# A change to a kernel

A Trainium2 kernel in raw Bass. Each change is traced through the code before it is run; then its result is given, and at the end why.

## The inputs

From the reference program:

~~~python
kernel_name = 'mk_macaron_d2_jaxref_r4_8c5c6d'
~~~

The reference program's inputs, by name, type and shape:

~~~text
L0_attn_x: float32 [8, 512, 256]
L0_attn_wq: float32 [256, 256]
L0_attn_wk: float32 [256, 256]
L0_attn_wv: float32 [256, 256]
L0_attn_in_proj_w: float32 [768, 256]
L0_attn_in_proj_b: float32 [768]
L0_attn_out_w: float32 [256, 256]
L0_attn_out_b: float32 [256]
L0_ffn_Wg: float32 [256, 8]
L0_ffn_W1: float32 [8, 256, 1024]
L0_ffn_b1: float32 [8, 1024]
L0_ffn_W2: float32 [8, 1024, 256]
L0_ffn_b2: float32 [8, 256]
L1_attn_w_q: float32 [16, 256, 64]
L1_attn_w_k: float32 [16, 256, 64]
L1_attn_w_v: float32 [16, 256, 64]
L1_attn_w_o: float32 [1024, 256]
L1_ffn_gate_w: float32 [16, 256]
L1_ffn_w1: float32 [16, 256, 128]
L1_ffn_w2: float32 [16, 128, 256]
L1_ffn_w3: float32 [16, 256, 128]
L1_ffn_ws1: float32 [256, 256]
L1_ffn_ws2: float32 [256, 256]
L1_ffn_ws3: float32 [256, 256]
~~~

## The kernel

This version passes the check below. Parts that the changes do not touch are left out, as marked.

~~~python
import concourse.bass as bass
from concourse import mybir
from contextlib import ExitStack
import numpy as np
F32 = mybir.dt.float32
F32R = mybir.dt.float32r
BF16 = mybir.dt.bfloat16
I32 = mybir.dt.int32
ALU = mybir.AluOpType
ACT = mybir.ActivationFunctionType
AX = mybir.AxisListType
ds = bass.ds
P = 128
TOK, D = 4096, 256
NT = TOK // P
KC = D // P
# ... lines 17 to 19 left out
BATCH, SEQ = 8, 512
# ... lines 21 to 26 left out
ROW = D + E0
C_ID, C_BLK, C_TRI, C_POW, C_IOTA, C_PART, C_TILE, C_END = 0, 128, 256, 384, 416, 544, 545, 577
# ... lines 29 to 49 left out
        last = dve.bn_stats(stats[:, t], xs[:, t])
# ... lines 51 to 67 left out
class Pools:
# ... lines 69 to 71 left out
        self.packs, self.at = 0, self.PACK
        ctx.enter_context(nc.cleanup_on_exit())
    def sb(self, name, shape, dt=F32):
        words = int(np.prod(shape[1:]))
        if words > self.SMALL or dt not in (F32, I32) or shape[0] != P:
            return self.ctx.enter_context(self.nc.sbuf_tensor(f"{self.tag}_{name}", shape, dt))
        if self.at + words > self.PACK:
            self.pack = self.ctx.enter_context(self.nc.sbuf_tensor(f"{self.tag}_small{self.packs}", [P, self.PACK], F32))
            self.packs, self.at = self.packs + 1, 0
        part = self.pack[:, self.at:self.at + words]
        self.at += words
        if dt != F32:
            part = part.bitcast(dt)
        dims = "abcd"[:len(shape) - 1]
        if len(dims) > 1:
            part = part.rearrange(f"p ({' '.join(dims)}) -> p {' '.join(dims)}", **dict(zip(dims, shape[1:])))
        return part
    def ps(self, name, shape, dt=F32):
        return self.ctx.enter_context(self.nc.psum_tensor(f"{self.tag}_{name}", shape, dt))
    def sem(self, name):
        return self.nc.alloc_semaphore(name=f"{self.tag}_{name}")
def ffn0_route(nc, tag, x_in, x_out, rows, wg, const, idx):
    with ExitStack() as ctx:
        pool = Pools(nc, ctx, tag)
        sb, ps, sem = pool.sb, pool.ps, pool.sem
# ... lines 97 to 144 left out
        ident = const[:, C_ID:C_ID + P]
        same_expert = const[:, C_BLK:C_BLK + P]
        before = const[:, C_TRI:C_TRI + P]
        block = ctx.enter_context(nc.Block())
# ... lines 149 to 195 left out
        def _(pe):
# ... lines 197 to 222 left out
            pe.transpose(sm[0:1, 0:P], top[:, 0:1], ident).then_inc(pe_done, 1)
# ... lines 224 to 231 left out
            pe.matmul(sm[:, 2:4], same_expert, tot2[:], start=True, stop=True, skip_group_check=True).then_inc(pe_done, 1)
# ... lines 233 to 338 left out
def ffn0_experts(nc, tag, rows, x_out, w1, b1, w2, b2, const, idx):
    with ExitStack() as ctx:
        pool = Pools(nc, ctx, tag)
        sb, ps, sem = pool.sb, pool.ps, pool.sem
# ... lines 343 to 357 left out
        t_ps = ps("t_ps", [P, 2, 512])
# ... lines 359 to 369 left out
        ident = const[:, C_ID:C_ID + P]
        block = ctx.enter_context(nc.Block())
# ... lines 372 to 420 left out
        def _(pe):
            def transposes(e):
                pe.wait_ge(gathered, (e + 1) * (16 * CC))
                for j in range(CC // 2):
                    if j >= 2:
                        pe.wait_ge(x_lo_done, e * (CC // 2) + (j - 1))
                    for c in range(2):
                        for k in range(KC):
                            last = pe.transpose(t_ps[:, j % 2, (k * 2 + c) * P:(k * 2 + c + 1) * P],
                                                xg[:, 2 * j + c, k * P:(k + 1) * P], ident)
                    last.then_inc(t_ready, 1)
            def up(e, b, n):
# ... lines 433 to 438 left out
                for k in range(KC):
                    cols = slice(g * GTOK, (g + 1) * GTOK)
# ... lines 441 to 443 left out
            def down(e, b, n):
# ... lines 445 to 448 left out
                for t in range(GT):
                    cols = slice(t * P, (t + 1) * P)
# ... lines 451 to 467 left out
        @block.scalar
        def _(act):
            def split_w(e, b, n):
# ... lines 471 to 474 left out
                cols = slice(n * WP, (n + 1) * WP)
                act.activation(w_hi[:, b, cols], raw[:, b, cols], ACT.Copy).then_inc(w_hi_done, 1)
            def split_x(e):
                for j in range(CC // 2):
                    act.wait_ge(t_ready, e * (CC // 2) + (j + 1))
                    act.activation(x_hi[:, :, j * 2 * P:(j + 1) * 2 * P], t_ps[:, j % 2].rearrange("p (k c) -> p k c", k=KC),
# ... lines 481 to 515 left out
        @block.vector
        def _(dve):
            def split_w(e, b, n):
                dve.wait_ge(w_hi_done, e * N + (n + 1))
                cols = slice(n * WP, (n + 1) * WP)
                dve.tensor_tensor(w_lo[:, b, cols], raw[:, b, cols], w_hi[:, b, cols].bitcast(F32), ALU.subtract).then_inc(w_lo_done, 1)
            def split_x(e, b):
                dve.wait_ge(gathered, (e + 1) * (16 * CC))
                dve.tensor_copy(gates[:, b], xg_gate(e, b)).then_inc(gates_done, 1)
                for j in range(CC // 2):
                    dve.wait_ge(x_hi_done, e * (CC // 2) + (j + 1))
                    cols = slice(j * 2 * P, (j + 1) * 2 * P)
                    dve.tensor_tensor(x_lo[:, :, cols], t_ps[:, j % 2].rearrange("p (k c) -> p k c", k=KC),
# ... lines 529 to 563 left out
def moe(nc, tag, x_in, x_out, gate_w, w1, w3, w2, const):
    with ExitStack() as ctx:
        pool = Pools(nc, ctx, tag)
        sb, ps, sem = pool.sb, pool.ps, pool.sem
# ... lines 568 to 596 left out
        ident = const[:, C_ID:C_ID + P]
        block = ctx.enter_context(nc.Block())
        t_ps = [h1_ps, h3_ps]
        lg_ps = o_ps[:].rearrange("p b t d -> p (b t d)")[:, 0:NT * E1].rearrange("p (t e) -> p t e", e=E1)
        def w_of(part, b, which, k):
            c = (which * KC + k) * INTER
            return part[:, b, c:c + INTER]
        def w2_of(part, b):
            return part[:, b, 2 * KC * INTER:UCOL]
        def loads_of(u, b):
            return 48 * (u // 2 + 1) if isinstance(u, int) else u * 24 + (24 if b else 48)
        @block.sync
        def _(sp):
            def weights(u, b):
                for n, w in enumerate((w1, w3)):
# ... lines 612 to 627 left out
        @block.tensor
        def _(pe):
            def transposes(g):
# ... lines 631 to 633 left out
                for t in range(GT):
                    for k in range(KC):
                        last = pe.transpose(t_ps[k][:, g % 2, t * P:(t + 1) * P], xn[:, g % 2, t, k * P:(k + 1) * P], ident)
# ... lines 637 to 651 left out
            def up(b, g, first):
# ... lines 653 to 656 left out
                for which, out in ((0, h1_ps), (1, h3_ps)):
                    for k in range(KC):
                        cols = slice(g * GTOK, (g + 1) * GTOK)
# ... lines 660 to 662 left out
            def down(b, g, first):
# ... lines 664 to 669 left out
                for t in range(GT):
                    cols = slice(t * P, (t + 1) * P)
# ... lines 672 to 687 left out
        @block.scalar
        def _(act):
# ... lines 690 to 697 left out
            for g in range(NG):
                act.wait_ge(t_ready, g + 1)
                cols = slice(g * GTOK, (g + 1) * GTOK)
                for k in range(KC):
                    last = act.activation(x_hi[:, k, cols], t_ps[k][:, g % 2], ACT.Copy)
# ... lines 703 to 727 left out
        @block.vector
        def _(dve):
# ... lines 730 to 745 left out
            for g in range(NG):
# ... lines 747 to 749 left out
                cols = slice(g * GTOK, (g + 1) * GTOK)
                for k in range(KC):
                    last = dve.tensor_tensor(x_lo[:, k, cols], t_ps[k][:, g % 2], x_hi[:, k, cols].bitcast(F32), ALU.subtract)
# ... lines 753 to 830 left out
H0, DK0 = 16, 16
QT = SEQ // P
QUADS = H0 // 4
STEPS = 2 * QT
LEAD = STEPS + 3
RINGS = 3
def attention0(nc, tag, x_in, x_out, wq, wk, wv, wqi, wki, wvi, b_in, b_row, wo, rope, mask, const):
    SCALE = DK0 ** -0.5
    with ExitStack() as ctx:
        pool = Pools(nc, ctx, tag)
        sb, ps, sem = pool.sb, pool.ps, pool.sem
        WC = KC * D
        NW = 7
        w_hi, w_lo = sb("w_hi", [P, NW, WC], F32R), sb("w_lo", [P, NW, WC], F32R)
# ... lines 845 to 851 stand in the diff
        mean, var, rstd, tmp = (sb(n, [P, GT]) for n in ("mean", "var", "rstd", "tmp"))
        half = sb("half", [P, GT], I32)
        x_hi, x_lo = sb("x_hi", [P, KC, SEQ], F32R), sb("x_lo", [P, KC, SEQ], F32R)
        turn = sb("turn", [P, 4, SEQ])
        r_f, r_hi, r_lo = sb("r_f", [P, KC, SEQ]), sb("r_hi", [P, KC, SEQ], F32R), sb("r_lo", [P, KC, SEQ], F32R)
        c_hi = [sb(f"{n}_hi", [P, 2, KC, SEQ], F32R) for n in "qk"]
        c_lo = [sb(f"{n}_lo", [P, 2, KC, SEQ], F32R) for n in "qk"]
        stacked = [sb(f"{n}_all", [P, QUADS, 2, SEQ], F32R) for n in "qk"]
        v = sb("v", [P, 2, QT, H0, 2 * DK0])
# ... lines 861 to 868 left out
        s_ps, t_ps, z_ps, m_ps = (ps(n, [P, banks, 512]) for n, banks in (("s_ps", 2), ("t_ps", 2), ("z_ps", 1), ("m_ps", RINGS)))
        w_in, c_in, wh_done, wl_done, c_done = sem("w_in"), sem("c_in"), sem("wh_done"), sem("wl_done"), sem("c_done")
# ... lines 871 to 873 left out
        m_ready, m_done = sem("m_ready"), [sem(f"m_done{n}") for n in range(RINGS)]
        r_f_ready, r_hi_done, r_lo_done, gp_own = sem("r_f_ready"), sem("r_hi_done"), sem("r_lo_done"), sem("gp_own")
        c_hi_done = [sem("q_hi_done"), sem("k_hi_done")]
        s_ready, mx_ready, nm_ready = sem("s_ready"), sem("mx_ready"), sem("nm_ready")
        st_ready, p_ready, pv_ready, zf_ready = (sem(n) for n in ("st_ready", "p_ready", "pv_ready", "zf_ready"))
        z_hi_done, stored = sem("z_hi_done"), sem("stored")
        xv = x_in.rearrange("(b t p) d -> b p t d", t=GT, p=P)
# ... lines 881 to 892 stand in the diff
                            ("k2", (13, 14)), ("v1", (15, 16)), ("v2", (21, 23))):
            for m, s in enumerate(steps):
# ... lines 895 to 902 stand in the diff
            return job[0] in ("x", "q1", "k1", "q2", "k2", "v1", "v2") or (job[0] in ("sq", "sk") and job[1] >= 2) or job == ("n", 3)
        LAST = [job for job in ORDER if not is_next(job)]
        assert len(ORDER) % RINGS == 0
        def use(job, b):
            if b is None:
                return BEFORE.index(job)
            if b == 0:
                return len(BEFORE) + FIRST.index(job)
            n = len(BEFORE) + len(FIRST) + (b - 1) * len(ORDER)
            if b < BATCH - 1:
                return n + ORDER.index(job)
            return n + (LAST.index(job) if b == BATCH - 1 else len(LAST) - len(ORDER) + AFTER.index(job))
# ... lines 915 to 925 left out
        def wait_made(eng, job, b):
            eng.wait_ge(m_ready, ready(job, b))
# ... lines 928 to 943 left out
        def jobs_at(s, first, last_one):
            return [job for job in JOBS[s] if not (first and job in AFTER) and not (last_one and is_next(job))]
        @block.sync
        def _(sp):
            sp.dma_start(xs[:], xv[0]).then_inc(xs_in, 16)
            for n, w in enumerate((wq, wk, wv, wqi, wki, wvi, wo)):
                sp.dma_start(raw[:, n].rearrange("p (k c) -> p k c", k=KC), w.rearrange("(k p) c -> p k c", p=P)).then_inc(w_in, 16)
            sp.dma_start(given, mask).then_inc(c_in, 16)
# ... lines 952 to 971 left out
        @block.tensor
        def _(pe):
            def take(job, b):
                if earlier(uses_before(job, b)):
                    pe.wait_ge(m_done[bank(job, b)], uses_before(job, b))
                return m_ps[:, bank(job, b)]
            def do(job, b, buf):
# ... lines 979 to 992 stand in the diff
                    for qt in range(QT):
                        last = pe.transpose(out[:, qt * P:(qt + 1) * P], nm_wide[:, qt].bitcast(F32), ident)
                elif kind == "zt":
                    pe.wait_ge(zf_ready, b * QUADS + m)
                    out = take(job, b)
                    for qt in range(QT):
                        last = pe.transpose(out[:, qt * P:(qt + 1) * P], zf[:, (m + 1) % 2, qt * P:(qt + 1) * P], ident)
                elif kind == "zT":
                    if m == 0:
                        wait_taken(pe, ("zt", 0), b)
                    out = take(job, b)
                    for t in range(2):
                        for k in range(KC):
                            c = (t * KC + k) * P
                            last = pe.transpose(out[:, c:c + P], z[:, 2 * m + t, k * P:(k + 1) * P], ident)
                elif kind == "o":
                    wait_taken(pe, ("zT", m), b)
                    out = take(job, b)
# ... lines 1011 to 1015 left out
                elif kind == "x":
                    if m == 0:
                        pe.wait_ge(xn_ready, batch + 1)
                    out = take(job, b)
                    for t in range(GT):
                        last = pe.transpose(out[:, t * P:(t + 1) * P], xn[:, t, m * P:(m + 1) * P], ident)
                elif kind == "v2":
                    if m == 0:
                        pe.wait_ge(r_lo_done, batch * 3 + 3)
                    out = take(job, b)
                    for t in range(2):
                        cols = slice((2 * m + t) * P, (2 * m + t + 1) * P)
# ... lines 1028 to 1030 left out
                else:
                    n = "qkv".index(kind[0])
# ... lines 1033 to 1037 left out
                    out = take(job, b)
                    for k in range(KC):
                        c = k * D + m * P
                        last = mm3(pe, out, w_hi[:, w, c:c + P], w_lo[:, w, c:c + P], hi[:, k], lo[:, k], k == 0, k == KC - 1)
                last.then_inc(m_ready, 1)
# ... lines 1043 to 1056 stand in the diff
                    pe.wait_ge(p_ready, unit)
                kt, a = j // 2, j % 2
                width = SEQ - kt * P
                for h in range(2):
                    rows = slice(64 * h, 64 * h + 64)
# ... lines 1062 to 1072 stand in the diff
                if kt == 0 and earlier(quad):
                    pe.wait_ge(zf_ready, quad)
                for g in range(4):
                    last = pe.matmul(z_ps[32 * g:32 * g + 32, 0, kt * P:SEQ], v[:, buf, kt, 4 * o + g],
                                     pt[:, kt % 2, g // 2, g % 2, 0:SEQ - kt * P], start=(kt == 0), stop=(kt == QT - 1),
                                     skip_group_check=True)
                last.then_inc(pv_ready, 1)
            def batch(b, buf, first, last_one):
# ... lines 1081 to 1088 stand in the diff
                        if not (last_one and ahead >= QUADS * STEPS):
                            if ahead % STEPS < 2:
                                for kind in ("sq", "sk"):
                                    wait_taken(pe, (kind, o, ahead % STEPS), b)
                            scores(quad * STEPS + (j + LEAD), ahead // STEPS % QUADS, ahead % STEPS)
                        shifted(quad * STEPS + j, o, j)
                        if j % 2 and j >= 3:
# ... lines 1096 to 1101 stand in the diff
            pe.wait_ge(c_done, 3)
            for job in BEFORE[:-1]:
                if job == ("q2", 0):
                    pe.wait_ge(wl_done, 3)
                do(job, None, 0)
            for unit in range(LEAD):
                if unit % STEPS < 2:
                    for kind in ("sq", "sk"):
                        wait_taken(pe, (kind, 2 + unit // STEPS, unit % STEPS), None)
                scores(unit, unit // STEPS, unit % STEPS)
            do(("n", 3), None, 0)
            wait_taken(pe, ("n", 3), None)
            for m in range(2):
                wait_taken(pe, ("v2", m), None)
            over_batches(pe, batch)
            values(BATCH * QUADS - 1, QUADS - 1, QT - 1, 1)
            for job in AFTER:
                do(job, BATCH, 0)
        @block.scalar
        def _(act):
            def copy(out, in_, done, **more):
                act.activation(out, in_, ACT.Copy, **more).then_inc(done, 1)
            def exp(quad, o, j):
                kt, a = j // 2, j % 2
                act.wait_ge(st_ready, quad * STEPS + (j + 1))
# ... lines 1127 to 1130 left out
                act.activation(pt[:, kt % 2, a, :, 0:width], t_ps[:, :, 0:width], ACT.Exp).then_inc(p_ready, 1)
            def high(kind, batch, b):
                n = batch * 3 + "qkv".index(kind)
                act.wait_ge(r_f_ready, n + 1)
                if kind == "q":
                    if b is not None:
                        wait_made(act, ("v2", 1), None if isinstance(b, int) and b == 0 else b - 1)
                else:
                    wait_made(act, ("q2" if kind == "k" else "k2", 1), b)
                copy(r_hi[:], r_f[:], r_hi_done)
            def do(job, b, buf):
                kind, m = job[0], job[1]
                if kind in ("sq", "sk"):
                    wait_made(act, job, b)
                    if b is not None and not (isinstance(b, int) and b * QUADS + m < 2):
                        act.wait_ge(st_ready, b * (QUADS * STEPS) + (m - 1) * STEPS)
                    copy(stacked["qk".index(kind[1])][:, (m + 2) % QUADS, job[2]], m_ps[:, bank(job, b)], m_done[bank(job, b)])
                elif kind == "n":
                    wait_made(act, job, b)
                    if b is not None and not (isinstance(b, int) and b * QUADS + m < 1):
                        act.wait_ge(st_ready, b * (QUADS * STEPS) + m * STEPS)
                    copy(nm_rows[:, (m + 1) % 2], m_ps[:, bank(job, b)], m_done[bank(job, b)])
                elif kind == "zT":
                    wait_made(act, job, b)
                    if not isinstance(b, int) or b > 1:
                        wait_made(act, ("o", 1), b - 1)
                    copy(z_hi[:, m], m_ps[:, bank(job, b)], z_hi_done)
                elif kind == "x":
                    wait_made(act, job, b)
                    if b is not None:
                        wait_made(act, ("v1", 1), None if isinstance(b, int) and b == 0 else b - 1)
                    copy(x_hi[:, m], m_ps[:, bank(job, b)], x_hi_done)
                elif kind in ("q2", "k2"):
                    n = "qk".index(kind[0])
                    wait_made(act, job, b)
                    if b is not None and (not isinstance(b, int) or b > 0):
                        wait_made(act, ("zt", 2), b - 1)
                    act.activation(c_hi[n][:, buf, m], m_ps[:, bank(job, b)], ACT.Identity,
                                   bias=bias[:, n, m:m + 1]).then_inc(c_hi_done[n], 1)
            def values_out(quad, o, b):
# ... lines 1171 to 1173 left out
                        wait_made(act, ("zt", o - 2), b)
                elif not isinstance(b, int) or b > 0:
                    wait_made(act, ("zt", o + 2), b - 1)
                copy(zf[:, (o + 1) % 2], z_ps[:, 0], zf_ready)
            def batch(b, buf, first, last_one):
# ... lines 1179 to 1197 stand in the diff
            copy(w_hi[:, 4:NW], raw[:, 4:NW], wh_done)
            for job in BEFORE[:-1]:
                if job == ("q2", 0):
                    act.wait_ge(bias_ready, 1)
                    high("q", 0, None)
                if job == ("k2", 0):
                    high("k", 0, None)
                if job == ("v2", 0):
                    high("v", 0, None)
                do(job, None, 0)
            do(("n", 3), None, 0)
            over_batches(act, batch)
            values_out(BATCH * QUADS - 1, 0, BATCH)
            for job in AFTER:
                do(job, BATCH, 0)
        @block.gpsimd
        def _(gp):
            def rotate(kind, batch, b):
                n = batch * 3 + "qkv".index(kind)
# ... lines 1217 to 1221 left out
                gp.tensor_tensor(r_f[:, 0], turn[:, 0], turn[:, 1], ALU.add).then_inc(gp_own, 1)
                gp.tensor_tensor(r_f[:, 1], turn[:, 2], turn[:, 3], ALU.subtract).then_inc(r_f_ready, 1)
            def low(kind, batch, b):
                n = batch * 3 + "qkv".index(kind)
                gp.wait_ge(r_hi_done, n + 1)
                gp.tensor_tensor(r_lo[:], r_f[:], r_hi[:].bitcast(F32), ALU.subtract).then_inc(r_lo_done, 1)
            def batch(b, buf, first, last_one):
                if not last_one:
# ... lines 1230 to 1238 left out
        @block.vector
        def _(dve):
# ... lines 1241 to 1273 left out
            def next_norm(s, b):
# ... lines 1275 to 1280 left out
                    better_root()
                if s == 22:
                    better_root()
                    better_root()
                if s == 24:
                    normalise(0, 2, b)
# ... lines 1287 to 1293 stand in the diff
                dve.tensor_reduce(nm[:, o % 2, qt, 2 * a:2 * a + 2], s_ps[:, :, 0:(qt + 1) * P], AX.X, ALU.max,
                                  negate=True).then_inc(mx_ready, 1)
            def maxima_out(quad, par, b, before):
                dve.wait_ge(mx_ready, quad * STEPS + STEPS)
                if before is not None:
# ... lines 1299 to 1303 left out
            def do(job, b, buf):
# ... lines 1305 to 1309 left out
                elif kind in ("q1", "k1", "v1"):
                    n = batch * 3 + "qkv".index(kind[0])
# ... lines 1312 to 1314 left out
                    dve.tensor_tensor(turn[:, 2 * m], m_ps[:, bank(job, b)], cos[:], ALU.mult)
                    dve.tensor_tensor(turn[:, 3 - 2 * m], m_ps[:, bank(job, b)], sin[:], ALU.mult).then_inc(m_done[bank(job, b)], 1)
                elif kind in ("q2", "k2"):
                    n = "qk".index(kind[0])
                    dve.wait_ge(c_hi_done[n], batch * 2 + (m + 1))
                    dve.scalar_tensor_tensor(c_lo[n][:, buf, m], m_ps[:, bank(job, b)], bias[:, n, m:m + 1],
                                             c_hi[n][:, buf, m].bitcast(F32), ALU.add, ALU.subtract).then_inc(m_done[bank(job, b)], 1)
                elif kind == "v2":
                    wait_made(dve, job, b)
                    if b is not None and earlier(b):
                        dve.wait_ge(pv_ready, b * (QUADS * QT))
                    row = rows_b[:, 0].rearrange("p (o h i) -> p o h i", o=1, i=DK0).to_broadcast([P, 2, H0, DK0])
                    dve.tensor_tensor(v[:, buf, 2 * m:2 * m + 2, :, 0:DK0],
                                      m_ps[:, bank(job, b)].rearrange("p (t h i) -> p t h i", t=2, i=DK0), row,
                                      ALU.add).then_inc(m_done[bank(job, b)], 1)
                elif kind == "zt":
# ... lines 1331 to 1335 left out
                    st.link(dve.reciprocal(inv[:, m % 2], each[:, :, :, DK0]))
                    c = (m - 1) % QUADS * 4 * DK0
                    dve.tensor_tensor(z[:, :, c:c + 4 * DK0].rearrange("p t (g i) -> p t g i", g=4), each[:, :, :, 0:DK0],
                                      inv[:, m % 2].unsqueeze(3).to_broadcast([P, QT, 4, DK0]), ALU.mult).then_inc(m_done[bank(job, b)], 1)
# ... lines 1340 to 1342 left out
                elif kind == "o":
# ... lines 1344 to 1347 left out
                    rows = slice(2 * m, 2 * m + 2)
                    dve.tensor_tensor(y[:, rows], m_ps[:, bank(job, b)].rearrange("p (t d) -> p t d", t=2), x_res[:, rows],
                                      ALU.add).then_inc(m_done[bank(job, b)], 1)
            def batch(b, buf, first, last_one):
                for o in range(QUADS):
# ... lines 1353 to 1366 stand in the diff
            dve.memset(v[:, :, :, :, DK0:DK0 + 1], 1.0)
            dve.memset(nm_wide[:].bitcast(F32), 0.0)
            tile_stats(0)
            moments()
            first_root()
# ... lines 1372 to 1381 left out
            dve.wait_ge(c_done, 3)
            dve.wait_ge(bias_ready, 1)
            for job in BEFORE:
                do(job, None, 0)
# ... lines 1386 to 1392 left out
            for unit in range(LEAD):
                maximum(unit, unit // STEPS, unit // STEPS, unit % STEPS)
                if unit == STEPS - 1:
# ... lines 1396 to 1408 left out
            for job in AFTER:
                do(job, BATCH, 0)
H1, DK1 = 16, 64
PAIRS = H1 // 2
def attention1(nc, tag, x_in, x_out, wq, wk, wv, wo, const):
    SCALE = DK1 ** -0.5
    with ExitStack() as ctx:
        pool = Pools(nc, ctx, tag)
        sb, ps, sem = pool.sb, pool.ps, pool.sem
# ... lines 1418 to 1429 left out
        sums, inv = sb("sums", [P, 2, 2 * QT]), sb("inv", [P, 2, 2 * QT])
# ... lines 1431 to 1435 left out
        s_ps, t_ps, z_ps, m_ps = (ps(n, [P, banks, 512]) for n, banks in (("s_ps", 4), ("t_ps", 2), ("z_ps", 1), ("m_ps", 1)))
# ... lines 1437 to 1440 left out
        m_ready, m_done = sem("m_ready"), sem("m_done")
# ... lines 1442 to 1448 left out
        ident = const[:, C_ID:C_ID + P]
        raw = pt[:].rearrange("p a b c d -> p (a b c d)").rearrange("p (n c) -> p n c", n=4)
        block = ctx.enter_context(nc.Block())
        def job_at(pr, s):
            if s < 2:
                return "qk"[s], (pr + 1) % PAIRS
# ... lines 1455 to 1461 left out
        ORDER = []
        for pr in range(PAIRS):
            for s in range(QT):
                if (pr, s) == (2, 0):
                    ORDER.append("o1")
                if job_at(pr, s):
                    ORDER.append((pr, s))
                if (pr, s) == (1, 3):
                    ORDER.append("o0")
        BEFORE = ["x0", "x1", "q", "k", "v0", "v1"]
        def number(place, b):
            if b is None:
                return BEFORE.index(place)
            if isinstance(b, int) and b == BATCH:
                return len(BEFORE) + BATCH * len(ORDER) - 2 - len(BEFORE) + ("o0", "o1").index(place)
            at = ORDER.index(place)
            if isinstance(b, int) and b == 0:
                return len(BEFORE) + at - sum(ORDER.index(o) < at for o in ("o0", "o1"))
            return b * len(ORDER) + (len(BEFORE) + at - 2)
        def skipped(pr, s, last_one):
            return last_one and (pr == 7 or (pr == 6 and s >= 2))
        def bank_of(s):
            return (s % 2) * 2
        @block.sync
        def _(sp):
            views = [w.rearrange("(k p) c -> p k c", p=P) for w in (wq, wk, wv, wo)]
            sp.dma_start(xs[:], xv[0]).then_inc(xs_in, 16)
            for n, view in enumerate(views):
# ... lines 1490 to 1500 left out
        @block.tensor
        def _(pe):
            def take(place, b):
                n = number(place, b)
                if not isinstance(n, int) or n > 0:
                    pe.wait_ge(m_done, n)
            def turn_x(k, place, b, batch):
                if k == 0:
                    pe.wait_ge(xn_ready, batch + 1)
                take(place, b)
                for t in range(GT):
                    last = pe.transpose(m_ps[:, t * P:(t + 1) * P], xn[:, t, k * P:(k + 1) * P], ident)
                last.then_inc(m_ready, 1)
            def project(kind, pr, place, b):
                which = "qk".index(kind)
                take(place, b)
# ... lines 1517 to 1520 left out
                last.then_inc(m_ready, 1)
            def project_v(hf, t, place, b):
                take(place, b)
# ... lines 1524 to 1527 left out
                last.then_inc(m_ready, 1)
            def scores(pair, s, buf):
# ... lines 1530 to 1532 left out
                cols, bank = slice(s * P, (s + 1) * P), bank_of(s)
                passes = ((q_hi, k_hi), (q_hi, k_lo), (q_lo, k_hi))
                for n, (q, k) in enumerate(passes):
                    for h in range(2):
                        rows = slice(h * DK1, (h + 1) * DK1)
                        last = pe.matmul(s_ps[:, bank + h], q[rows, buf, cols], k[rows, buf], start=(n == 0), stop=(n == 2),
                                         skip_group_check=True)
                last.then_inc(s_ready, 1)
            def turn_p(pair, s):
                g = pair * QT + s
                for h in range(2):
# ... lines 1544 to 1548 left out
                    for kt in range(QT):
                        last = pe.transpose(t_ps[:, h, kt * P:(kt + 1) * P], prob[:, bank_of(s) + h, kt * P:(kt + 1) * P], ident)
                    last.then_inc(t_ready, 1)
            def spread_sums(pair, buf, more=1):
                pe.wait_ge(wide_ready, pair + 1)
                pe.wait_ge(pt_act, pair * QT + (QT + more))
                for qt in range(QT):
                    last = pe.transpose(t_ps[:, 0, qt * P:(qt + 1) * P], wide[:, buf, qt].rearrange("p h c -> p (h c)"), ident)
                last.then_inc(r_ready, 1)
            def values(pair, kt, pr, buf):
# ... lines 1559 to 1563 left out
                for h in range(2):
                    rows = slice(h * DK1, (h + 1) * DK1)
                    c = (pr % 4) * P + h * DK1
                    last = pe.matmul(z_ps[rows, 0], v[:, pr // 4, kt, c:c + DK1], pt[:, buf, h, kt], start=(kt == 0),
                                     stop=(kt == QT - 1), skip_group_check=True)
                if kt == QT - 1:
                    last.then_inc(pv_ready, 1)
            def outputs(hf, b):
                pe.wait_ge(z_lo_done, b * PAIRS)
                take(f"o{hf}", b)
                for t in range(2):
                    cols = slice((hf * 2 + t) * P, (hf * 2 + t + 1) * P)
# ... lines 1576 to 1578 left out
                last.then_inc(m_ready, 1)
            def job(pr, s, b):
                kind, at = job_at(pr, s)
                if kind == "x":
                    turn_x(at, (pr, s), b, b + 1)
                elif kind == "v":
                    project_v(*at, (pr, s), b)
                else:
                    project(kind, at, (pr, s), b)
            def batch(b, first, last_one):
                for pr in range(PAIRS):
                    pair, buf = b * PAIRS + pr, pr % 2
                    has_next = not (last_one and pr == PAIRS - 1)
                    has_prev = not (first and pr == 0)
                    for s in range(QT):
                        has_job = job_at(pr, s) and not skipped(pr, s, last_one)
# ... lines 1595 to 1636 left out
        @block.scalar
        def _(act):
            def copy(out, in_, done, scale=1.0):
                act.activation(out, in_, ACT.Copy, scale=scale).then_inc(done, 1)
            def exp(pair, s, buf):
# ... lines 1642 to 1645 left out
                for h in range(2):
                    at = bank_of(s) + h
                    if not isinstance(g, int) or g >= 2:
                        act.wait_ge(t_ready, g * 2 + (h - 3))
                    act.activation(prob[:, at], s_ps[:, at], ACT.Exp, bias=nmx[:, at:at + 1],
                                   accum_out=sums[:, buf, h * QT + s:h * QT + s + 1]).then_inc(p_ready, 1)
            def evac(pair, s, buf):
# ... lines 1653 to 1656 left out
                copy(pt[:, buf, 0, :, s * P:(s + 1) * P], t_ps[:, 0].rearrange("p (k q) -> p k q", k=QT), pt_act)
            def job(kind, at, buf, n, batch):
                act.wait_ge(m_ready, n + 1)
                if kind == "x":
                    copy(x_hi[:, at], m_ps, x_hi_done)
                elif kind == "q":
                    copy(q_hi[:, buf], m_ps, q_hi_done, SCALE)
                elif kind == "k":
                    copy(k_hi[:, buf], m_ps, k_hi_done)
                else:
                    used = batch * PAIRS - PAIRS // 2 * (1 - at[0])
                    if not isinstance(used, int) or used > 0:
                        act.wait_ge(pv_ready, used)
                    copy(v[:, at[0], at[1]], m_ps, m_done)
            def sums_out(pair):
# ... lines 1672 to 1674 left out
                copy(rt[:], t_ps[:, 0], rt_done)
            def z_hi_part(pair, c):
                act.wait_ge(zf_ready, pair + 1)
                copy(z_hi[:, c], zf[:], z_hi_done)
            def batch(b, first, last_one):
                for pr in range(PAIRS):
                    pair, buf = b * PAIRS + pr, pr % 2
                    has_next = not (last_one and pr == PAIRS - 1)
                    for s in range(QT):
                        late = (pr, s) == (2, 0) and not first
                        has_job = job_at(pr, s) and not skipped(pr, s, last_one)
                        if s == 1 and not (first and pr == 0):
                            sums_out(pair - 1)
                        if s == 1 and not (first and pr <= 1):
                            if pr == 2 and not first:
                                act.wait_ge(m_ready, number("o1", b) + 1)
                            z_hi_part(pair - 2, (pr - 2) % PAIRS)
                        if has_job and not late:
                            kind, at = job_at(pr, s)
                            job(kind, at, 1 - buf, number((pr, s), b), b + 1 if pr == 7 else b)
# ... lines 1695 to 1701 left out
            for n in range(4):
                act.wait_ge(w_in[n], 16)
                copy(w_hi[n][:], raw[:, n], wh_done)
# ... lines 1705 to 1723 left out
        @block.gpsimd
# ... lines 1725 to 1741 left out
        @block.vector
        def _(dve):
            st = Steps(dve, own)
            def maximum(pair, s):
                dve.wait_ge(s_ready, pair * QT + (s + 1))
                at = bank_of(s)
                dve.tensor_reduce(nmx[:, at:at + 2], s_ps[:, at:at + 2], AX.X, ALU.max, negate=True).then_inc(mx_ready, 1)
            def evac(pair, s, buf):
# ... lines 1750 to 1752 left out
                dve.tensor_copy(pt[:, buf, 1, :, s * P:(s + 1) * P], t_ps[:, 1].rearrange("p (k q) -> p k q", k=QT)).then_inc(pt_dve, 1)
# ... lines 1754 to 1797 left out
            def job(kind, at, buf, pair, batch):
                if kind == "x":
                    dve.wait_ge(x_hi_done, batch * KC + (at + 1))
                    lo(x_lo[:, at], m_ps, x_hi[:, at], m_done)
# ... lines 1802 to 1820 left out
            def residual(hf, b):
                dve.wait_ge(m_ready, number(f"o{hf}", b) + 1)
# ... lines 1823 to 1825 left out
                rows = slice(hf * 2, hf * 2 + 2)
                last = dve.tensor_tensor(y[:, rows], m_ps.rearrange("p (t d) -> p t d", t=2), x_sum[:, rows], ALU.add)
                last.then_inc(m_done, 1)
            def batch(b, first, last_one):
                for pr in range(PAIRS):
                    pair, buf = b * PAIRS + pr, pr % 2
                    has_next = not (last_one and pr == PAIRS - 1)
                    for s in range(QT):
                        late = (pr, s) == (2, 0) and not first
                        has_job = job_at(pr, s) and not skipped(pr, s, last_one)
# ... lines 1836 to 1849 left out
                        if not last_one:
# ... lines 1851 to 1888 left out
def program(nc, x, wg, w1, b1, w2, b2, wq, wk, wv, wqi, wki, wvi, b_in, b_row, wo, rope, mask,
            gate, m1, m3, m2, aq, ak, av, ao, constants, out):
    hold = [nc.dram_tensor(f"x{n}_dram", (TOK, D), F32, kind="Internal").ap() for n in range(2)]
    rows = nc.dram_tensor("rows_dram", (TOK, ROW), F32, kind="Internal").ap()
    with ExitStack() as ctx:
        const = ctx.enter_context(nc.sbuf_tensor("const", [P, C_END], F32))
        const_in = ctx.enter_context(nc.semaphore("const_in"))
        with nc.Block() as block:
            @block.sync
# ... lines 1898 to 1900 left out
        def ffn0(tag, x_in, x_out):
            with ExitStack() as held:
                idx = held.enter_context(nc.sbuf_tensor(f"{tag}_idx", [P, E0, CC], I32))
                ffn0_route(nc, tag + "r", x_in, x_out, rows, wg, const, idx)
                ffn0_experts(nc, tag + "e", rows, x_out, w1, b1, w2, b2, const, idx)
# ... lines 1906 to 1911 left out
def constants_array():
    c = np.zeros((P, C_END), np.float32)
    p = np.arange(P)
    c[:, C_ID:C_ID + P] = np.eye(P)
    c[:, C_BLK:C_BLK + P] = p[:, None] // SEG == p // SEG
    c[:, C_TRI:C_TRI + P] = (p[:, None] // SEG == p // SEG) & (p[:, None] < p)
    c[:, C_POW:C_POW + C_IOTA - C_POW] = 0.5 ** np.arange(C_IOTA - C_POW)
    c[:, C_IOTA:C_IOTA + P] = p
    c[:, C_PART] = p
    c[:, C_TILE:C_END] = np.arange(C_END - C_TILE)
    return c
def rotation_tables():
    theta = (10000.0 ** (-2.0 * (np.arange(D // 2) - 1.0) / D)).astype(np.float32)
    angle = np.arange(SEQ, dtype=np.float32)[:, None] * theta[None]
# ... lines 1926 to 1940 stand in the diff
           L1_attn_w_v, L1_attn_w_o, L1_ffn_gate_w, L1_ffn_w1, L1_ffn_w2, L1_ffn_w3, L1_ffn_ws1, L1_ffn_ws2,
           L1_ffn_ws3):
    import concourse.bacc as bacc
    from concourse.bass_utils import run_bass_kernel_spmd
    a = np.asarray
    perm = np.concatenate([np.arange(0, D, 2), np.arange(1, D, 2)])
    in_w, in_b = a(L0_attn_in_proj_w), a(L0_attn_in_proj_b)
    heads = lambda w: a(w).transpose(1, 0, 2).reshape(D, -1)
    both = lambda w, s: np.concatenate([a(w), a(s).reshape(D, 2, P).transpose(1, 0, 2)])
    arrays = {
# ... lines 1951 to 1963 left out
        "b_row": np.stack([in_b[2 * D:], a(L0_attn_out_b)]),
# ... lines 1965 to 1968 left out
        "m1": both(L1_ffn_w1, L1_ffn_ws1),
        "m3": both(L1_ffn_w3, L1_ffn_ws3),
        "m2": np.concatenate([a(L1_ffn_w2), a(L1_ffn_ws2).reshape(2, P, D)]),
# ... lines 1972 to 1978 left out
    given = {f"{name}_dram": np.ascontiguousarray(array) for name, array in arrays.items()}
# ... lines 1980 to 1982 left out
    result = run_bass_kernel_spmd(nc, [given], core_ids=[0])
    return result.results[0]["out_dram"].reshape(BATCH, SEQ, D)
~~~

## The check

Each version is built for the chip and then run in the instruction-level simulator with its race detector on. The run must end, and the outputs must be finite and agree with the reference within bounds. A version can fail by a data race, a semaphore race, a deadlock, NaN or inf, wrong values, a read of memory that it has not written, or a refusal by the build. The simulator fills memory that was never written with NaN and refuses most reads of bytes that still belong to an earlier tile.

## Change 1, to the kernel above

~~~diff
--- before.py
+++ after.py
@@ -845,7 +845,7 @@
         bias = sb("bias", [P, 2, KC])
         rows_b = sb("rows_b", [P, 2, D])
         cos, sin = sb("cos", [P, SEQ]), sb("sin", [P, SEQ])
-        ident_b, mask_b = sb("ident_b", [P, P], BF16), sb("mask_b", [P, P], BF16)
+        ident_b, mask_b = sb("ident_b", [P, 2, P], BF16), sb("mask_b", [P, 2, P], BF16)
         place_c = sb("place_c", [P, 8, P], F32R)
         xs, xn, x_res, y = (sb(n, [P, GT, D]) for n in ("xs", "xn", "x_res", "y"))
         stats = sb("stats", [P, GT, 6])
@@ -881,12 +881,12 @@
         ov = x_out.rearrange("(b t p) d -> b p t d", t=GT, p=P)
         ident = const[:, C_ID:C_ID + P]
         raw = pt[:].rearrange("p a b c d -> p (a b c d)")[:, 0:NW * WC].rearrange("p (n c) -> p n c", n=NW)
-        given = turn[:].rearrange("p a b -> p (a b)")[:, 0:9 * P].rearrange("p (n c) -> p n c", n=9)
+        given = turn[:].rearrange("p a b -> p (a b)")[:, 0:12 * P].rearrange("p (n c) -> p n c", n=12)
         block = ctx.enter_context(nc.Block())
         JOBS = [[] for _ in range(QUADS * STEPS)]
         for o in range(QUADS):
-            for j, kind in enumerate(("sq", "sk", "sq", "sk")):
-                JOBS[o * STEPS + j].append((kind, o, j // 2))
+            for j, kind in ((0, "sq"), (2, "sk")):
+                JOBS[o * STEPS + j] += [(kind, o, 0), (kind, o, 1)]
             JOBS[o * STEPS + 4].append(("zt", o))
             JOBS[o * STEPS + 6].append(("n", o))
         for kind, steps in (("x", (0, 1)), ("q1", (3, 4)), ("k1", (5, 6)), ("zT", (7, 8)), ("q2", (9, 10)), ("o", (11, 12)),
@@ -895,8 +895,8 @@
                 JOBS[s].append((kind, m))
         ORDER = [job for jobs in JOBS for job in jobs]
         BEFORE = [(kind, m) for kind in ("x", "q1", "k1", "q2", "v1", "k2") for m in range(2)]
-        BEFORE += [(kind, 2, a) for a in range(2) for kind in ("sq", "sk")] + [("v2", 0), ("v2", 1)]
-        BEFORE += [(kind, 3, a) for a in range(2) for kind in ("sq", "sk")] + [("n", 3)]
+        BEFORE += [(kind, 2, a) for kind in ("sq", "sk") for a in range(2)] + [("v2", 0), ("v2", 1)]
+        BEFORE += [(kind, 3, a) for kind in ("sq", "sk") for a in range(2)] + [("n", 3)]
         AFTER = [("zt", 0)] + [(kind, m) for kind in ("zT", "o") for m in range(2)]
         FIRST = [job for job in ORDER if job not in AFTER]
         def is_next(job):
@@ -979,14 +979,20 @@
                 kind, m = job[0], job[1]
                 batch = 0 if b is None else b + 1
                 if kind in ("sq", "sk"):
-                    if m == 2 and job[2] == 0 and kind == "sq":
+                    if job[2] == 1:
+                        return
+                    if m == 2 and kind == "sq":
                         wait_all_taken(pe, [(which, half_) for which in ("q2", "k2") for half_ in range(2)], b, job)
-                    n, pair = "qk".index(kind[1]), (m + 2) % QUADS * 2 + job[2]
-                    rows, at = slice(pair % 4 * 32, pair % 4 * 32 + 32), pair // 4
-                    held = buf if m >= 2 else 1 - buf
-                    out = take(job, b)
-                    pe.matmul(out, place_c[rows, 2 * n], c_hi[n][rows, held, at], start=True, stop=False, skip_group_check=True)
-                    last = pe.matmul(out, place_c[rows, 2 * n + 1], c_lo[n][rows, held, at], start=False, stop=True, skip_group_check=True)
+                    n, held = "qk".index(kind[1]), buf if m >= 2 else 1 - buf
+                    both = [(take((kind, m, a), b), (m + 2) % QUADS * 2 + a) for a in range(2)]
+                    for part, compact in enumerate((c_hi[n], c_lo[n])):
+                        for out, pair in both:
+                            rows, at = slice(pair % 4 * 32, pair % 4 * 32 + 32), pair // 4
+                            last = pe.matmul(out, place_c[rows, 2 * n + part], compact[rows, held, at], start=(part == 0),
+                                             stop=(part == 1), skip_group_check=True)
+                            if part:
+                                last.then_inc(m_ready, 1)
+                    return
                 elif kind == "n":
                     pe.wait_ge(nm_ready, b * QUADS + (m + 2) if b is not None else 1)
                     out = take(job, b)
@@ -1043,14 +1049,17 @@
             def scores(unit, o, j):
                 if earlier(unit):
                     pe.wait_ge(mx_ready, unit)
-                qt, a = j // 2, j % 2
+                qt, a = QT - 1 - j // 2, j % 2
                 kw = (qt + 1) * P
                 for h in range(2):
                     rows = slice(64 * h, 64 * h + 64)
                     pe.matmul(s_ps[:, h, 0:kw], stacked[0][rows, o, a, kw - P:kw], stacked[1][rows, o, a, 0:kw], start=True,
                               stop=False, skip_group_check=True)
-                for h in range(2):
-                    last = pe.matmul(s_ps[:, h, kw - P:kw], ident_b[:], mask_b[:], start=False, stop=True, skip_group_check=True)
+                for n in range(2):
+                    for h in range(2):
+                        rows = slice(64 * h, 64 * h + 64)
+                        last = pe.matmul(s_ps[:, h, kw - P:kw], ident_b[rows, n], mask_b[rows, n], start=False, stop=(n == 1),
+                                         skip_group_check=True)
                 last.then_inc(s_ready, 1)
             def shifted(unit, o, j):
                 if earlier(unit):
@@ -1062,11 +1071,14 @@
                     pe.matmul(t_ps[:, h, 0:width], stacked[1][rows, o, a, kt * P:(kt + 1) * P], stacked[0][rows, o, a, kt * P:SEQ],
                               start=True, stop=False, skip_group_check=True)
                 for h in range(2):
-                    rows = slice(64 * h, 64 * h + 32)
+                    rows = slice(64 * h, 64 * h + 64)
                     pe.matmul(t_ps[:, h, 0:width], place_c[rows, 4 + 2 * a + h], nm_rows[rows, o % 2, kt * P:SEQ], start=False,
                               stop=False, skip_group_check=True)
-                for h in range(2):
-                    last = pe.matmul(t_ps[:, h, 0:P], mask_b[:], ident_b[:], start=False, stop=True, skip_group_check=True)
+                for n in range(2):
+                    for h in range(2):
+                        rows = slice(64 * h, 64 * h + 64)
+                        last = pe.matmul(t_ps[:, h, 0:P], mask_b[rows, n], ident_b[rows, n], start=False, stop=(n == 1),
+                                         skip_group_check=True)
                 last.then_inc(st_ready, 1)
             def values(quad, o, kt, buf):
                 pe.wait_ge(p_ready, quad * STEPS + (2 * kt + 2))
@@ -1081,8 +1093,6 @@
                 for o in range(QUADS):
                     quad = b * QUADS + o
                     for j in range(STEPS):
-                        for job in jobs_at(o * STEPS + j, first, last_one):
-                            do(job, b, 1 - buf)
                         if o * STEPS + j in (25, 26) and not last_one:
                             wait_taken(pe, ("v2", o * STEPS + j - 25), b)
                         ahead = o * STEPS + j + LEAD
@@ -1096,6 +1106,8 @@
                             values(quad, o, (j - 3) // 2, buf)
                         if j == 1 and not (first and o == 0):
                             values(quad - 1, (o - 1) % QUADS, QT - 1, buf if o else 1 - buf)
+                        for job in jobs_at(o * STEPS + j, first, last_one):
+                            do(job, b, 1 - buf)
                     if not (last_one and o == QUADS - 1):
                         wait_taken(pe, ("n", o), b)
             pe.wait_ge(wl_done, 1)
@@ -1179,19 +1191,19 @@
                 for o in range(QUADS):
                     quad = b * QUADS + o
                     for j in range(STEPS):
-                        for job in jobs_at(o * STEPS + j, first, last_one):
-                            do(job, b, 1 - buf)
                         exp(quad, o, j)
                         if j == 1 and not (first and o == 0):
                             values_out(quad - 1, o, b)
+                        for job in jobs_at(o * STEPS + j, first, last_one):
+                            do(job, b, 1 - buf)
                         if not last_one:
                             for kind, at in (("q", 7), ("k", 11), ("v", 19)):
                                 if o * STEPS + j == at:
                                     high(kind, b + 1, b)
             act.wait_ge(c_in, 80)
-            copy(ident_b[:], ident, c_done)
-            copy(mask_b[:], given[:, 0], c_done)
-            copy(place_c[:], given[:, 1:9], c_done)
+            copy(ident_b[:], given[:, 8:10], c_done)
+            copy(mask_b[:], given[:, 10:12], c_done)
+            copy(place_c[:], given[:, 0:8], c_done)
             act.wait_ge(w_in, 16 * NW)
             copy(w_hi[:, 0:3], raw[:, 0:3], wh_done)
             copy(w_hi[:, 3], raw[:, 3], wh_done, scale=SCALE)
@@ -1287,7 +1299,7 @@
                 if s == 25:
                     normalise(2, GT, b)
             def maximum(unit, quad, o, j):
-                qt, a = j // 2, j % 2
+                qt, a = QT - 1 - j // 2, j % 2
                 dve.wait_ge(s_ready, unit + 1)
                 if j == 0 and (not isinstance(quad, int) or quad >= 2):
                     dve.wait_ge(nm_ready, quad - 1)
@@ -1353,14 +1365,14 @@
                     quad = b * QUADS + o
                     for j in range(STEPS):
                         s = o * STEPS + j
-                        for job in jobs_at(s, first, last_one):
-                            do(job, b, 1 - buf)
                         ahead = s + LEAD
                         if not (last_one and ahead >= QUADS * STEPS):
                             maximum(quad * STEPS + (j + LEAD), quad + (j + LEAD) // STEPS, ahead // STEPS, ahead % STEPS)
                             if ahead % STEPS == STEPS - 1:
                                 before = (("n", o - 1), b) if o else (("n", 3), None if isinstance(b, int) and b == 0 else b - 1)
                                 maxima_out(quad + 1, (o + 1) % 2, b, before)
+                        for job in jobs_at(s, first, last_one):
+                            do(job, b, 1 - buf)
                         if not last_one:
                             next_norm(s, b)
             st.link(dve.memset(v[:], 0.0))
@@ -1926,15 +1938,18 @@
     return np.stack([np.cos(angle).T, np.sin(angle).T]).astype(np.float32)
 def mask_array():
     p = np.arange(P)
-    m = np.zeros((P, 9, P), np.float32)
-    m[:, 0] = np.where(p[None] > p[:, None], -1e30, 0.0)
+    m = np.zeros((P, 12, P), np.float32)
     to = p % 32 // DK0 * 64 + p % DK0
     for n, blocks in enumerate(((0, 1), (2,), (0, 2), (1,))):
         for block in blocks:
-            m[p, 1 + n, to + block * DK0] = 1.0
+            m[p, n, to + block * DK0] = 1.0
     for h in range(4):
         for first in (0, 64):
-            m[first + h, 5 + h] = m[first + 4 + h, 5 + h] = 1.0
+            m[first + h, 4 + h] = m[first + 4 + h, 4 + h] = 1.0
+    for n in range(2):
+        row = p % 64 + 64 * n
+        m[p, 8 + n, row] = 1.0
+        m[:, 10 + n] = np.where(p[None] > row[:, None], -1e30, 0.0)
     return m
 def kernel(L0_attn_x, L0_attn_wq, L0_attn_wk, L0_attn_wv, L0_attn_in_proj_w, L0_attn_in_proj_b, L0_attn_out_w,
            L0_attn_out_b, L0_ffn_Wg, L0_ffn_W1, L0_ffn_b1, L0_ffn_W2, L0_ffn_b2, L1_attn_w_q, L1_attn_w_k,
~~~

### Trace

1. Hunks in order.
   - `ident_b`, `mask_b` grow from [P, P] to [P, 2, P] BF16.
   - `given` covers 12 blocks of `turn`.
   - `JOBS` puts both sq halves at step 0 and both sk halves at step 2 of each quad. `BEFORE` gets the same order.
   - PE `do` issues an sq or sk pair together, in two `m_ps` banks.
   - `scores` walks qt from 3 down and splits the mask matmul into two 64-row parts. `shifted` splits its mask matmul the same way, and its nm matmul reads 64 rows instead of 32.
   - PE, scalar and vector `batch` move jobs behind scores/shifted/values, exp/values_out and maximum/maxima_out.
   - The prologue copies are re-indexed, `maximum` reverses qt, and `mask_array` is rebuilt with 12 blocks.

2. Shapes and space. `turn` is [P, 4, 512], 2048 words. 12*128 = 1536 words fit. The two BF16 tensors are allocated on their own by `sb` and grow by 256 bytes each, 512 in all. The declared shape of `mask` stands in omitted lines, but the array is (P, 12, P), as `given` now is. Copies: `given[:, 8:10]`, `[:, 10:12]` and `[:, 0:8]` match [P,2,P], [P,2,P] and [P,8,P]. There are still three `c_done` increments, and vector waits `c_done, 3` before its BEFORE jobs overwrite `turn`. Closed.

3. Table contents. Placement was at 1+n and is at n; the copy began at 1 and begins at 0, so `place_c[:, n]` is the same. The nm blocks sat at 5+h and are at 4+h, again `place_c[:, 4+h]`. Unchanged values.

4. Does the split mask still give the full mask? For h, n, partition p has `row = p % 64 + 64 * n`. In `scores`, out[i, j] sums ident[p, i]*mask[p, j]: n=0 fills rows 0..63 and n=1 rows 64..127, each with -1e30 where j > i. The other terms are products with 0, finite. In `shifted`, out[i, j] is -1e30 where i > j, key above query. Both halves h hold the same tables, since `row` uses p % 64. Correct.

5. Accumulation and banks. In `scores`, the first matmul on `s_ps[:, h, 0:kw]` has start=True, which sets the bits on its columns; the mask matmuls land on kw-P:kw inside them with start=False. By the Trainium skill's PSUM page, different row tiles must not write one bank at the same time. Rows 0..63 always write bank h=0 and rows 64..127 bank h=1, in scores and shifted alike, so no two row tiles share a bank inside a unit. The nm matmul with K=64 keeps this.

6. Are rows 32..63 and 96..127 of `nm_rows` written? The scalar copy takes `m_ps[:, bank]` over all partitions, and the transpose writes `out[:, ...]` on all 128 from `nm_wide[:, qt]`, zeroed by `dve.memset(nm_wide[:].bitcast(F32), 0.0)`. `place_c[:, 4..7]` is zero on those rows. So zero is added, no NaN.

7. Reversed qt. Unit 0 of a quad uses qt=3, kw=512, and reads all of `stacked[1]`; the stacked copies write full 512 columns. `maximum` uses the same qt and reads 0:(qt+1)*P, exactly what was written. `nm[:, o % 2, qt, ...]` gets all four qt before `maxima_out` waits `mx_ready` for the eighth. Its reuse wait at j == 0 precedes any write of the quad. Closed.

8. Pair issue. `take` runs for a=0 and a=1 first, then hi for both, then lo for both with one `m_ready` each, in order a=0, a=1. `ORDER` has them adjacent, so their use numbers are n and n+1, and the banks differ. The a=1 call returns without effect. Row tiles are pair % 4 = 0,1 or 2,3, each into its own bank, hi and lo of one bank from the same tile. Each bank has its own start. Filters `is_next` and AFTER treat both halves alike, and the length is 16+4+4+18 = 42, divisible by 3.

9. Can the early take of a=1 deadlock? It needs use n-2 evacuated. Step 2 of a quad 0: order sq0, sq1, x0, x1, sk0, sk1. sk0 needs sq1 taken (scalar, step 0); sk1 needs x0 taken (vector, step 0, after `x_hi_done`). Neither depends on sk. Step 16: sq0, sq1, v1(1), with earlier uses k2(1) and v1(0) from steps 14 and 15. The `wait_all_taken` call is on the first sq at the same index as before; its body is left out, but q2 and k2 precede it.

10. Moved jobs, cross-engine order. PE step s: `scores` waits mx_ready from vector step s-1, and `shifted` waits p_ready from exp at s-1. Vector and scalar reach these before their jobs at s-1. At step s, exp(s) and maximum(s) depend only on PE work issued before jobs(s). A PE take in jobs(s) needs evacuations at steps up to s, which come after exp(s) and maximum(s), already fed. No cycle.

11. Did moving the jobs break a wait that needs them? Scores with ahead % 8 < 2 falls at j=5 and 6 and waits sq and sk of this o, made at j=0 and 2 and copied by scalar. With o=2, j=5, ahead=32: slot 0 of the next batch comes from m=2, made at steps 16 and 18. `n` at step 6 needs nm_ready from vector step 4, and PE's `wait_taken(("n", o))` still follows at quad end. `zt` at step 4 needs zf from scalar step 1, itself fed by PE values at j=1. The v2 waits at 25 and 26 follow jobs at 21 and 23. `high` stays after jobs at 7, 11, 19, and k at 11 needs q2(1) made at 10.

12. Buffer reuse. Overwriting `stacked` slot (m+2)%4 waits st_ready up to quad m-2 complete, independent of the move. `c_hi` is rewritten after `("zt", 2)` of the previous batch, step 20; its last sk reader is now at step 10. `nm_rows` waits st_ready b*32+m*8, satisfied by step 6. `t_ps` and `s_ps` are still guarded by p_ready and mx_ready. Last batch: m=0,1 jobs stay, sq with m>=2 is filtered, and `scores` for ahead >= 32 is skipped too.

13. Prologue. BEFORE runs sq2 pair, sk2 pair, v2, sq3 pair, sk3 pair, n. Scalar and PE iterate the same list, and `("sk", 3, 1)` is made before unit 9 waits for it. Scalar's high("v") before v2 needs rotation work from v1, made earlier. Closed.

14. Weighing. No fault follows. The riskiest new access is the paired matmul into two ring banks, closed by both `take` calls ahead of it and `m_ready` raised in ORDER order; next is the 64-row nm read, closed by the nm_wide memset. Residual doubt lies in the omitted helpers, `wait_all_taken` and `over_batches`. The forecast is a pass.

Verdict before the run: it passes the check (chance of passing: 85 in 100).

### Result

The version passed the check. It also gave the right result on a Trainium2 chip.

## Why change 1 passed

A near version failed with a data race:

~~~text
PsumBankConflict: PSUM bank conflict (core 0): PE WRITE(b_s_ps) and the earlier PE WRITE(b_s_ps) both use PSUM bank 0, partitions 0-31, and nothing orders them: the earlier instruction is PE instruction #2949 and engine PE is only synchronized with PE instructions through #2941. PSUM collision: two Tensor Engine matmuls from different row tiles (stationary operands at SBUF partitions 0 and 64, tiling mode 64x128) write the same PSUM bank quadrant (partitions 0-127 and 0-127) without ordering. The PE array runs different row tiles of one tiling mode concurrently; on trn2 this is NRT error 1004 (PSUM_COLLISION) at 4 or more fp32 columns per matmul and silently wrong sums at 1-2 columns.
[cut]
~~~

From that version to this one:

~~~diff
--- before.py
+++ after.py
@@ -846,5 +846,5 @@
         rows_b = sb("rows_b", [P, 2, D])
         cos, sin = sb("cos", [P, SEQ]), sb("sin", [P, SEQ])
-        ident_b, mask_b = sb("ident_b", [P, P], BF16), sb("mask_b", [P, P], BF16)
+        ident_b, mask_b = sb("ident_b", [P, 2, P], BF16), sb("mask_b", [P, 2, P], BF16)
         place_c = sb("place_c", [P, 8, P], F32R)
         xs, xn, x_res, y = (sb(n, [P, GT, D]) for n in ("xs", "xn", "x_res", "y"))
@@ -882,5 +882,5 @@
         ident = const[:, C_ID:C_ID + P]
         raw = pt[:].rearrange("p a b c d -> p (a b c d)")[:, 0:NW * WC].rearrange("p (n c) -> p n c", n=NW)
-        given = turn[:].rearrange("p a b -> p (a b)")[:, 0:9 * P].rearrange("p (n c) -> p n c", n=9)
+        given = turn[:].rearrange("p a b -> p (a b)")[:, 0:12 * P].rearrange("p (n c) -> p n c", n=12)
         block = ctx.enter_context(nc.Block())
         JOBS = [[] for _ in range(QUADS * STEPS)]
@@ -1056,8 +1056,9 @@
                     pe.matmul(s_ps[:, h, 0:kw], stacked[0][rows, o, a, kw - P:kw], stacked[1][rows, o, a, 0:kw], start=True,
                               stop=False, skip_group_check=True)
-                for n, h in ((0, 0), (1, 1), (1, 0), (0, 1)):
-                    rows = slice(64 * n, 64 * n + 64)
-                    last = pe.matmul(s_ps[:, h, kw - P:kw], ident_b[rows], mask_b[rows], start=False, stop=(n != h),
-                                     skip_group_check=True)
+                for n in range(2):
+                    for h in range(2):
+                        rows = slice(64 * h, 64 * h + 64)
+                        last = pe.matmul(s_ps[:, h, kw - P:kw], ident_b[rows, n], mask_b[rows, n], start=False, stop=(n == 1),
+                                         skip_group_check=True)
                 last.then_inc(s_ready, 1)
             def shifted(unit, o, j):
@@ -1074,7 +1075,9 @@
                     pe.matmul(t_ps[:, h, 0:width], place_c[rows, 4 + 2 * a + h], nm_rows[rows, o % 2, kt * P:SEQ], start=False,
                               stop=False, skip_group_check=True)
-                for n, h in ((0, 0), (1, 1), (1, 0), (0, 1)):
-                    rows = slice(64 * n, 64 * n + 64)
-                    last = pe.matmul(t_ps[:, h, 0:P], mask_b[rows], ident_b[rows], start=False, stop=(n != h), skip_group_check=True)
+                for n in range(2):
+                    for h in range(2):
+                        rows = slice(64 * h, 64 * h + 64)
+                        last = pe.matmul(t_ps[:, h, 0:P], mask_b[rows, n], ident_b[rows, n], start=False, stop=(n == 1),
+                                         skip_group_check=True)
                 last.then_inc(st_ready, 1)
             def values(quad, o, kt, buf):
@@ -1199,7 +1202,7 @@
                                     high(kind, b + 1, b)
             act.wait_ge(c_in, 80)
-            copy(ident_b[:], ident, c_done)
-            copy(mask_b[:], given[:, 0], c_done)
-            copy(place_c[:], given[:, 1:9], c_done)
+            copy(ident_b[:], given[:, 8:10], c_done)
+            copy(mask_b[:], given[:, 10:12], c_done)
+            copy(place_c[:], given[:, 0:8], c_done)
             act.wait_ge(w_in, 16 * NW)
             copy(w_hi[:, 0:3], raw[:, 0:3], wh_done)
@@ -1936,13 +1939,16 @@
 def mask_array():
     p = np.arange(P)
-    m = np.zeros((P, 9, P), np.float32)
-    m[:, 0] = np.where(p[None] > p[:, None], -1e30, 0.0)
+    m = np.zeros((P, 12, P), np.float32)
     to = p % 32 // DK0 * 64 + p % DK0
     for n, blocks in enumerate(((0, 1), (2,), (0, 2), (1,))):
         for block in blocks:
-            m[p, 1 + n, to + block * DK0] = 1.0
+            m[p, n, to + block * DK0] = 1.0
     for h in range(4):
         for first in (0, 64):
-            m[first + h, 5 + h] = m[first + 4 + h, 5 + h] = 1.0
+            m[first + h, 4 + h] = m[first + 4 + h, 4 + h] = 1.0
+    for n in range(2):
+        row = p % 64 + 64 * n
+        m[p, 8 + n, row] = 1.0
+        m[:, 10 + n] = np.where(p[None] > row[:, None], -1e30, 0.0)
     return m
 def kernel(L0_attn_x, L0_attn_wq, L0_attn_wk, L0_attn_wv, L0_attn_in_proj_w, L0_attn_in_proj_b, L0_attn_out_w,
~~~

The risky place is the mask matmul, now contracted in two 64-row parts. The PSUM skill page states that different row tiles must not write one bank at the same time, and that software must prevent it. In `scores` and `shifted`, `rows = slice(64 * h, 64 * h + 64)` ties the row tile to bank `h`: rows from partition 0 write only bank 0, rows from 64 only bank 1. That holds for the leading matmuls, the `nm_rows` matmul and both mask parts. The index `n` picks a table block instead of a partition range, and `row = p % 64 + 64 * n` stores both parts of identity and mask in each half of the partitions, so all 128 terms are still summed per bank.

The near version used `rows = slice(64 * n, 64 * n + 64)` with `(n, h)` in `((0, 0), (1, 1), (1, 0), (0, 1))`. Its pair (1, 0) sends rows from 64 into bank 0, where rows from 0 had written, with no wait between. The message reports this: two PE writes of `b_s_ps`, bank 0, stationary operands at partitions 0 and 64, mode 64x128. Which two of the matmuls instruction #2949 and its partner are is likely, not named. The same order in `shifted` is a likely second conflict, not reported. The original kernel's unsplit `ident_b[:]`, `mask_b[:]` spanned all rows and had no separate row tiles for the mask.

The trace in hindsight. The forecast was right. Step 5 decided it, with step 4 on the table values. One detail of step 9 is incomplete: "with earlier uses k2(1) and v1(0)" leaves out n(1). With three ring banks, the uses that the sq pair at step 16 must find evacuated are n(1) and k2(1); v1(0) is the one that v1(1) needs. All are issued earlier, so the conclusion stands. Step 14 ranked the paired placement matmuls riskiest, while the near run failed at the score bank that step 5 had closed. The bodies of `wait_all_taken` and `over_batches` were left out; the pass settles that doubt for this version.

To carry over. When a full-height matmul is split into row tiles that accumulate into several PSUM banks, list (start partition of the stationary operand, bank) for every matmul and check that no bank quadrant gets two different row tiles of one tiling mode without a wait or an explicit drain between them; duplicating a constant table in both halves lets each tile keep its own bank.
